# A change to a kernel

A Trainium2 kernel in raw Bass. Each change is traced through the code before it is run; then its result is given, and at the end why.

## The inputs

The reference program's inputs, by name, type and shape:

~~~text
x: float32 [4, 1024, 512]
cond_2048: float32 [4, 1024]
cond_1024: float32 [4, 512]
L0_cond_norm1_g: float32 [512]
L0_cond_norm1_b: float32 [512]
L0_cond_norm2_g: float32 [512]
L0_cond_norm2_b: float32 [512]
L0_cond_Wx: float32 [1024, 512]
L0_cond_bx: float32 [1024]
L0_cond_Wz: float32 [1024, 512]
L0_cond_bz: float32 [1024]
L0_cond_Wf: float32 [512, 1024]
L0_cond_bf: float32 [512]
L0_cond_Wada: float32 [1536, 1024]
L0_cond_bada: float32 [1536]
L0_cond_Wc1: float32 [1024, 1024]
L0_cond_bc1: float32 [1024]
L0_cond_Wc2: float32 [1024, 1024]
L0_cond_bc2: float32 [1024]
L0_cond_Wdbc1: float32 [96, 1024]
L0_cond_Wdt1: float32 [1024, 64]
L0_cond_bdt1: float32 [1024]
L0_cond_Alog1: float32 [1024, 16]
L0_cond_Dp1: float32 [1024]
L0_cond_Wdbc2: float32 [96, 1024]
L0_cond_Wdt2: float32 [1024, 64]
L0_cond_bdt2: float32 [1024]
L0_cond_Alog2: float32 [1024, 16]
L0_cond_Dp2: float32 [1024]
~~~

## The kernel

This version passes the check below. Parts that the changes do not touch are left out, as marked.

~~~python
import math
import concourse.bass as bass
from concourse import mybir
from contextlib import ExitStack
fp32 = mybir.dt.float32
ALU = mybir.AluOpType
ACT = mybir.ActivationFunctionType
B, S, D, E, N, R = 4, 1024, 512, 1024, 16, 64
P = 128
TC = 512
NC = B * S // TC
DT = D // P
ET = E // P
KE = E // P
TB = TC // P
RD = R + 2 * N
# ... lines 17 to 19 left out
NU = 2 * B * ET
def setup_kernel(nc, t, scratch):
    with ExitStack() as ctx:
        def sb(name, shape):
            return ctx.enter_context(nc.sbuf_tensor(name, shape, fp32))
        def sem(name):
            return ctx.enter_context(nc.semaphore(name))
# ... lines 27 to 29 left out
        wz = sb("wz", [P, KE, D])
# ... lines 31 to 54 left out
        ps = [ctx.enter_context(nc.psum_tensor(f"ps{i}", [P, TC], fp32)) for i in range(8)]
# ... lines 56 to 82 left out
        def _(sp):
# ... lines 84 to 113 left out
            for f in range(NF):
# ... lines 115 to 119 left out
                if f in (1, 2):
                    half = slice((f - 1) * KE // 2, f * KE // 2)
# ... lines 122 to 142 left out
        def _(pool):
# ... lines 144 to 153 left out
            with pool.Fori(0, NC // 2) as b:
                for k in range(2):
# ... lines 156 to 162 left out
                    for j in range(TB):
                        last = nc.gpsimd.tensor_tensor(xsk[:, j, :], xin[:, k, j, :], bfb[:], ALU.add)
# ... lines 165 to 223 left out
        def _(dve):
# ... lines 225 to 243 left out
            nc.vector.tensor_tensor(rows[:, 6, :], ps[7][0:B, :], rows[:, 6, :], ALU.add).then_inc(row_step, 1)
            dve.wait_ge(gs_in, 16)
            def normalise(c, b, k):
                for half in range(2):
                    for j in range(TB):
                        if half == 0 and j == 0:
                            dve.wait_ge(x_in[k], 16 * (b + 1))
                        if half == 1:
                            dve.wait_ge(x1_ready, TB * c + j + 1)
                        nc.vector.bn_stats(st[:, j, :], xin[:, k, j, :]).then_inc(stats_step, 1)
                    dve.wait_ge(stats_step, 16 * c + 8 * half + TB)
# ... lines 255 to 257 left out
                    dve.wait_ge(stats_step, 16 * c + 8 * half + 8)
                    nc.vector.tensor_scalar(ve[:], mv[:, :, 1], EPS, None, ALU.add).then_inc(ve_ready, 1)
                    if half == 0:
                        for j in range(TB):
                            nc.vector.scalar_tensor_tensor(out=xin[:, k, j, :], in0=xin[:, k, j, :], scalar=mv[:, j, 0:1],
                                                           in1=gain[:], op0=ALU.subtract, op1=ALU.mult).then_inc(n1_ready, 1)
                        dve.wait_ge(rs_ready, 2 * c + 1)
                        for j in range(TB):
                            dve.wait_ge(n1_ready, TB * c + j + 1)
                            nc.vector.scalar_tensor_tensor(out=xin[:, k, j, :], in0=xin[:, k, j, :], scalar=rs[:, j:j + 1],
                                                           in1=shift[:], op0=ALU.mult, op1=ALU.add).then_inc(x1_ready, 1)
                    else:
                        dve.wait_ge(rs_ready, 2 * c + 2)
                        for j in range(TB):
                            nc.vector.tensor_scalar(xn2[:, bass.ds(TB * c + j, 1), :], xin[:, k, j, :], mv[:, j, 0:1],
                                                    rs[:, j:j + 1], ALU.subtract, ALU.mult).then_inc(n2_ready, 1)
            with dve.Fori(0, NC // 2) as b:
# ... lines 275 to 280 left out
            nc.vector.tensor_copy(wproj[:, 1].rearrange("p a r -> p (a r)"), ps[6][:, 0:DT * RD]).then_inc(proj_ready[1], 1)
            nc.vector.tensor_copy(dbias[:, 1:2], ps[6][0:RD, DT * RD:DT * RD + 1]).then_inc(proj_ready[1], 1)
            dve.wait_ge(proj_ready[1], 2)
            dve.wait_ge(bcz_ready, NF)
            nc.vector.tensor_scalar(par[:, 0, :, PBX], par[:, 0, :, PBX], -LOW, None, ALU.add).then_inc(par_ready, 1)
            nc.vector.tensor_tensor(par[:, :, :, PZD], par[:, :, :, PBZ], par[:, :, :, PDP],
                                    ALU.mult).then_inc(par_ready, 1)
            for c in range(NC):
# ... lines 289 to 291 left out
                nc.vector.tensor_scalar(dbo[:, 1, :], ps[c % 2][0:RD, :], dbias[:, 1:2], None,
                                        ALU.add).then_inc(dbo_ready[1], 1)
        @block.tensor
        def _(pe):
            def modulate():
                pe.wait_ge(silu_ready, 1)
                pe.wait_ge(wada_in, 32)
                for m in range(2):
                    for k in range(KE):
                        last = nc.tensor.matmul(ps[6 + m][0:B, :], ct[:, k * B:(k + 1) * B], wada[:, k, m * D:(m + 1) * D],
                                                start=(k == 0), stop=(k == KE - 1))
                    last.then_inc(ada_mm, 1)
                pe.wait_ge(row_step, 1)
                for k in range(KE):
                    last = nc.tensor.matmul(ps[7][0:B, :], ct[:, k * B:(k + 1) * B], wada[:, k, 2 * D:3 * D],
                                            start=(k == 0), stop=(k == KE - 1))
                last.then_inc(ada_mm, 1)
            def transposed(f):
# ... lines 310 to 313 left out
                for k in range(DT):
                    last = nc.tensor.matmul(ps[2 + f % 2][:, k * P:(k + 1) * P], wcz[:, f % 2, k * P:(k + 1) * P],
                                            ident[:], start=True, stop=True, is_transpose=True)
                for k in range(DT):
# ... lines 318 to 321 left out
                last = nc.tensor.matmul(ps[5 + d][0:RD, DT * RD:DT * RD + 1], wdbc[:, d, e, :],
                                        par[:, d, e, PBZ:PBZ + 1], start=False, stop=(e == ET - 1),
                                        skip_group_check=True)
                last.then_inc(wczt_mm, 1)
            def transpose_tokens(c, d):
                pe.wait_ge(n2_ready, TB * (c + 1))
                if c + d > 0:
                    pe.wait_ge(xnt_ready, DT * c + d)
                for j in range(TB):
                    last = nc.tensor.matmul(ps[7][:, j * P:(j + 1) * P], xn2[:, TB * c + j, d * P:(d + 1) * P],
                                            ident[:], start=True, stop=True, is_transpose=True)
                last.then_inc(xnt_mm, 1)
            def project(d, c, bank):
                for k in range(DT):
                    last = nc.tensor.matmul(bank[0:RD, :], wproj[:, d, k, :], xn_tile(c, k),
                                            start=(k == 0), stop=(k == DT - 1))
                last.then_inc(dbc_mm[d], 1)
            pe.wait_ge(wz_in, 16)
            pe.wait_ge(id_ready, 2)
            for f in range(NF + 1):
# ... lines 342 to 347 left out
                for k in range(KE):
                    if f < NF:
                        last = nc.tensor.matmul(ps[f % 2][:], wct[:, f % 2, k, :], wz[:, k, :],
                                                start=(k == 0), stop=(k == KE - 1))
                        if k == KE - 1:
                            last.then_inc(fold_mm, 1)
# ... lines 354 to 361 left out
                if f < NF:
                    for k in range(KE):
                        last = nc.tensor.matmul(ps[4][:, f:f + 1], wct[:, f % 2, k, :], bz[:, k:k + 1],
                                                start=(k == 0), stop=(k == KE - 1), skip_group_check=True)
                    last.then_inc(bias_mm, 1)
                if f >= FX:
                    c = f - FX
                    pe.wait_ge(proj_ready[0], 2)
                    pe.wait_ge(xnt_ready, DT * (c + 1))
                    if c >= 1:
                        pe.wait_ge(dbo_ready[0], c)
                    project(0, c, ps[5])
            pe.wait_ge(wcz_ready, NF)
            pe.wait_ge(proj_ready[1], 2)
            for c in range(NC):
                if c >= 2:
                    pe.wait_ge(dbo_ready[1], c - 1)
                project(1, c, ps[c % 2])
# ... lines 380 to 383 left out
HR = 4
DR = 3
BR = 3
# ... lines 387 to 389 left out
def before(kinds, q):
    return sum(KINDS.count(x) * (q // N) + KINDS[:q % N].count(x) for x in kinds)
POOLED = [q for q in range(NU * N) if kind(q) != "A"]
TURNED = [q for q in range(NU * N) if kind(q) == "A"]
def inflow_step(i):
    return max(POOLED[i - DR] + 1, POOLED[i] // N * N - 2)
INFLOWS_AT = {q: [i for i in range(DR, len(POOLED)) if inflow_step(i) == q] for q in range(NU * N)}
def ssm_kernel(nc, t, scratch):
    with ExitStack() as ctx:
        def sb(name, shape):
            return ctx.enter_context(nc.sbuf_tensor(name, shape, fp32))
        def sem(name):
            return ctx.enter_context(nc.semaphore(name))
        ident, par = t["ident"], t["par_sb"]
        cres = sb("cres", [P, N, S])
        bst = sb("bst", [P, BR, S])
        dbu = sb("dbu", [P, DR, S])
        hbuf = sb("hbuf", [P, HR, S])
        xn = sb("xn", [P, 2, DT, TC])
        dl = sb("dl", [KD, S])
        delta, du = (sb(n, [P, 2, S]) for n in ("delta", "du"))
        soft, ud, yrd, silu, ybuf, dec, dut = (sb(n, [P, S]) for n in (
            "soft", "ud", "yrd", "silu", "ybuf", "dec", "dut"))
        abuf = sb("abuf", [P, 2, S])
        bt = sb("bt", [P, 2, ET, N])
        wf = sb("wf", [P, ET, D])
        wz = sb("wzs", [P, 2, D])
        wdt = sb("wdt", [KD, 2, P])
        wx = sb("wx", [P, D])
        skip, xres, gateb = (sb(n, [P, D]) for n in ("skip", "xres", "gateb"))
        y = ctx.enter_context(nc.psum_tensor("y", [P, S], fp32))
        slot = [ctx.enter_context(nc.psum_tensor(f"slot{i}", [P, S], fp32)) for i in range(2)]
# ... lines 422 to 428 stand in the diff
        turned, bt_mm, dut_mm, scaled, bt_ready, dut_ready = (sem(n) for n in (
            "turned", "bt_mm", "dut_mm", "scaled", "bt_ready", "dut_ready"))
        ones_ready, dps_mm, z_mm, mx_mm, ytr_mm, ud_mm, summed, proj_mm = (sem(n) for n in (
            "ones_ready", "dps_mm", "z_mm", "mx_mm", "ytr_mm", "ud_mm", "summed", "proj_mm"))
        soft_step, soft_ready, ud_ready, decay_ready, y_read, sig_step, sig_ready = (sem(n) for n in (
            "soft_step", "soft_ready", "ud_ready", "decay_ready", "y_read", "sig_step", "sig_ready"))
        delta_ready, du_ready, scanned, dve_prod, silu_ready, gated, proj_read = (sem(n) for n in (
            "delta_ready", "du_ready", "scanned", "dve_prod", "silu_ready", "gated", "proj_read"))
        pool_b, pool_prod, res_step, out_ready = (sem(n) for n in ("pool_b", "pool_prod", "res_step", "out_ready"))
        block = ctx.enter_context(nc.Block())
        TAIL = (B - 1) * ET
# ... lines 440 to 443 left out
        def pair(k):
            return k // (2 * ET) * ET + k % ET
        def half(h):
            return slice(h * TC, (h + 1) * TC)
# ... lines 448 to 455 left out
        def projection_of(k):
            return (k // (2 * ET) - 1) * ET + k % ET if gates(k) and k >= 2 * ET else None
        def wait_scanned_out(eng, q):
            if kind(q) == "V":
                eng.wait_ge(dve_prod, before("V", q + 1))
            else:
                eng.wait_ge(scanned, q + 1)
        def wait_product(eng, q):
            if kind(q) == "V":
                eng.wait_ge(dve_prod, before("V", q + 1))
# ... lines 466 to 485 stand in the diff
                sp.dma_start(wz[:, k % 2, :], scratch["wz"][wtile(k)]).then_inc(unit_in[k % 2], 16)
                sp.dma_start(wdt[:, k % 2, :], t["wdtT"][wtile(k)]).then_inc(unit_in[k % 2], 16)
            def load_dl(g):
                for h in range(2):
                    sp.dma_start(dl[0:R, half(h)], scratch["dl"][g % 2, g // 2 * 2 + h]).then_inc(dl_in, 16)
                sp.dma_start(dl[R:R + N, :], scratch["bc"][g % 2, g // 2, 0:N, :]).then_inc(dl_in, 16)
            def load_tokens(b, h):
                sp.dma_start(xn[:, h], scratch["xn"][2 * b + h]).then_inc(xn_in[h], 16)
            def load_b(i):
                q = POOLED[i]
                g = q // SEQ
                sp.dma_start(bst[:, i % BR, :],
                             scratch["bc"][g % 2, g // 2, q % N, :].partition_broadcast(P)).then_inc(b_in[i % BR], 16)
            def load_c(g, n):
                sp.dma_start(cres[:, n, :],
                             scratch["bc"][g % 2, g // 2, N + n, :].partition_broadcast(P)).then_inc(c_in[n], 16)
# ... lines 502 to 517 stand in the diff
            def load_gated(i, landed):
                sp.dma_start(yp_tile(i), scratch["yg"][i // ET].rearrange("e p t -> p e t")[
                    :, :, i % ET * P:(i % ET + 1) * P]).then_inc(landed, 16)
            def store_gated(k):
                sp.wait_ge(gated, 2 * pair(k) + 2)
                sp.dma_start(scratch["yg"][k // (2 * ET), k % ET], ybuf[:]).then_inc(yg_out, 16)
# ... lines 524 to 529 stand in the diff
            for h in range(2):
# ... lines 531 to 541 stand in the diff
                block_before = projection_of(k - 1) if k > 0 else None
                for c in range(N):
                    q = N * k + c
                    if kind(q) != "A" and before("VP", q) + BR < len(POOLED):
# ... lines 546 to 551 stand in the diff
                    if c == 0 and backward(k) and e == ET - 1 and k + 1 < NU:
                        for h in range(2):
                            sp.wait_ge(z_mm, 2 * k + h + 1)
# ... lines 555 to 562 stand in the diff
                        sp.dma_start(wx[:], t["wxT"][e]).then_inc(wx_in, 16)
                    if c == 5 and k > 0 and not backward(k - 1):
                        sp.wait_ge(y_read, k)
                        sp.dma_start(scratch["yf"][pair(k - 1)], yrd[:]).then_inc(y_out, 16)
                    if c == 5 and k > 0 and has_mx(k - 1) and not backward(k - 1):
                        sp.wait_ge(silu_ready, 2 * mx_index(k - 1) + 2)
                        sp.dma_start(scratch["si"][pair(k - 1)], silu[:]).then_inc(si_out, 16)
                    if c == 6 and e == ET - 2 and k + 2 < NU:
                        sp.wait_ge(dps_mm, 2 * (k + 2))
                        load_dl((k + 2) // ET)
                    if c == 6 and block_before is not None:
                        store_result(block_before)
                    if c == 10 and gates(k):
                        store_gated(k - 1)
                        if backward(k):
                            sp.wait_ge(si_out, 16 * (ET - 1) * (b + 1))
                            sp.dma_start(silu[:], scratch["si"][pair(k)]).then_inc(si_in, 16)
# ... lines 580 to 590 stand in the diff
                        wait_product(sp, q - 5)
                        load_c(k // ET + 1, c - 5)
# ... lines 593 to 616 stand in the diff
            def delta_product(k):
                pe.wait_ge(unit_in[k % 2], 32 * (k // 2 + 1))
                pe.wait_ge(dl_in, 48 * (k // ET + 1))
                for h in range(2):
                    if k >= 2 and has_mx(k - 2):
                        pe.wait_ge(silu_ready, 2 * mx_index(k - 2) + h + 1)
                    elif k >= 2 and h == 0 and projection_of(k - 2) is not None:
                        pe.wait_ge(proj_read, projection_of(k - 2) + 1)
                    elif k >= 1:
                        pe.wait_ge(dut_ready, 2 * k - 1 + h)
                    nc.tensor.matmul(mb[h][:], wdt[:, k % 2, :], dl[:, half(h)], start=True, stop=True).then_inc(dps_mm, 1)
            def z_part(k, h, ks):
                if 0 in ks:
                    pe.wait_ge(xn_in[h], 16 * (k // (2 * ET) + 1))
                    if k > 0 and gates(k - 1):
                        pe.wait_ge(gated, 2 * pair(k - 2) + h + 1)
                    else:
                        pe.wait_ge(delta_ready, 2 * k + h + 1)
                for i in ks:
                    last = nc.tensor.matmul(mb[h][:], wz[:, k % 2, i * P:(i + 1) * P], xn[:, h, i, :],
                                            start=(i == 0), stop=(i == DT - 1))
                if DT - 1 in ks:
                    last.then_inc(z_mm, 1)
            def mx_part(k, h, ks):
                if 0 in ks:
                    pe.wait_ge(wx_in, 16 * (mx_index(k) + 1))
                    pe.wait_ge(dut_ready, 2 * (k + 1) + h + 1)
                for i in ks:
                    last = nc.tensor.matmul(mb[h][:], wx[:, i * P:(i + 1) * P], xn[:, h, i, :],
                                            start=(i == 0), stop=(i == DT - 1))
                if DT - 1 in ks:
                    last.then_inc(mx_mm, 1)
            def skip_terms(k):
                pe.wait_ge(ud_ready, 2 * k + 2)
                if k > 0:
                    pe.wait_ge(y_read, k)
                for j in range(ET):
                    last = nc.tensor.matmul(y[:, j * P:(j + 1) * P], ud[:, j * P:(j + 1) * P], ident[:],
                                            start=(j % TB == 0), stop=False, is_transpose=True, skip_group_check=True)
                last.then_inc(ud_mm, 1)
            def sum_chunk(q):
                wait_product(pe, q)
                for j in range(ET):
                    last = nc.tensor.matmul(y[:, j * P:(j + 1) * P], hbuf[:, q % HR, j * P:(j + 1) * P], ident[:],
                                            start=False, stop=(q % N == N - 1), is_transpose=True,
                                            skip_group_check=True)
                last.then_inc(summed, 1)
            def turn_inflow(q):
                a = before("A", q)
                pe.wait_ge(scaled, 2 * (a + 1))
                wait_scanned_out(pe, q - 2)
                for j in range(ET):
                    last = nc.tensor.matmul(slot[q % 2][:, j * P:(j + 1) * P], abuf[:, a % 2, j * P:(j + 1) * P],
                                            ident[:], start=True, stop=True, is_transpose=True)
                last.then_inc(turned, 1)
            def turn_b(g):
                pe.wait_ge(du_ready, 2 * ET * g + 1)
                pe.wait_ge(dl_in, 48 * (g + 1))
                for j in range(ET):
                    last = nc.tensor.matmul(mb[0][:, j * N:(j + 1) * N], dl[R:R + N, j * P:(j + 1) * P],
                                            ident[R:R + N, R:R + N], start=True, stop=True, is_transpose=True)
                last.then_inc(bt_mm, 1)
            def turn_du(k, h):
                pe.wait_ge(du_ready, 2 * k + h + 1)
                if h == 0 and k % ET == 0:
                    pe.wait_ge(bt_ready, k // ET + 1)
                for j in range(TB):
                    last = nc.tensor.matmul(mb[h][:, j * P:(j + 1) * P],
                                            du[:, k % 2, (TB * h + j) * P:(TB * h + j + 1) * P], ident[:],
                                            start=True, stop=True, is_transpose=True)
                last.then_inc(dut_mm, 1)
# ... lines 688 to 708 stand in the diff
            def project(i, bank, es):
                if 0 in es:
                    wait_loaded(pe, i)
                    pe.wait_ge(wf_in, 16)
                for e in es:
# ... lines 714 to 725 stand in the diff
                z_part(0, h, range(DT))
            turn_b(0)
            for h in range(2):
                turn_du(0, h)
            for k in range(NU):
                e, zs = k % ET, z_step(k)
                new_b = (k + 1) % ET == 0
                for c in range(N):
                    q = N * k + c
                    if kind(q) == "A":
                        turn_inflow(q)
                    if c == 3:
                        if k + 1 < NU:
# ... lines 739 to 742 left out
                    if c == 0 and k > 0 and has_mx(k - 1):
                        mx_part(k - 1, 1, range(2, DT))
                    if c == 0 and k > 0 and projection_of(k - 1) is not None:
                        project(projection_of(k - 1), mb[0], range(ET // 2, ET))
                    if c == 7 and gates(k):
                        transpose_y(k - 1)
                    if k + 1 < NU:
                        if zs <= c < zs + 4:
                            z_part(k + 1, (c - zs) // 2, range((c - zs) % 2 * 2, (c - zs) % 2 * 2 + 2))
                        if c == zs + 4 and new_b:
                            turn_b((k + 1) // ET)
                        if c == (zs + 5 if new_b else zs + 4):
                            turn_du(k + 1, 0)
                        if c == zs + 6:
# ... lines 757 to 774 stand in the diff
            def softplus_start(k):
                if k > 0:
                    act.wait_ge(delta_ready, 2 * k)
                if k >= 2 and has_mx(k - 2):
                    act.wait_ge(silu_ready, 2 * mx_index(k - 2) + 2)
                for h in range(2):
                    act.wait_ge(dps_mm, 2 * k + h + 1)
                    nc.scalar.activation(soft[:, half(h)], mb[h][:], ACT.Abs).then_inc(soft_step, 1)
                act.wait_ge(soft_step, 3 * k + 2)
                nc.scalar.activation(soft[:], soft[:], ACT.Exp, scale=-1.0).then_inc(soft_step, 1)
            def softplus_end(k):
                act.wait_ge(soft_step, 3 * k + 3)
                nc.scalar.activation(soft[:], soft[:], ACT.Ln, bias=1.0).then_inc(soft_ready, 1)
            def skip_half(k, h):
                f = wtile(k)
                act.wait_ge(z_mm, 2 * k + h + 1)
                if k > 0:
                    act.wait_ge(ud_mm, k)
                nc.scalar.activation(ud[:, half(h)], mb[h][:], ACT.Identity, scale=par[:, f // ET, f % ET, PDP:PDP + 1],
                                     bias=par[:, f // ET, f % ET, PZD:PZD + 1]).then_inc(ud_ready, 1)
            def sigmoid_half(k, h):
                i = 2 * mx_index(k) + h
                act.wait_ge(mx_mm, i + 1)
                nc.scalar.activation(soft[:, half(h)], mb[h][:], ACT.Relu,
                                     bias=par[:, 0, k % ET, PBX:PBX + 1]).then_inc(sig_step, 1)
                act.wait_ge(sig_step, 3 * i + 1)
                nc.scalar.activation(soft[:, half(h)], soft[:, half(h)], ACT.Exp, scale=-1.0).then_inc(sig_step, 1)
                act.wait_ge(sig_step, 3 * i + 2)
                nc.scalar.activation(soft[:, half(h)], soft[:, half(h)], ACT.Ln, scale=math.exp(-LOW),
                                     bias=1.0).then_inc(sig_step, 1)
                act.wait_ge(sig_step, 3 * i + 3)
                nc.scalar.activation(soft[:, half(h)], soft[:, half(h)], ACT.Exp, scale=-1.0).then_inc(sig_ready, 1)
            def copy_y(k):
                act.wait_ge(summed, N * (k + 1))
                if k > 0 and backward(k - 1):
                    act.wait_ge(ytr_mm, 2 * pair(k - 1) + 2)
                elif k > 0:
                    act.wait_ge(y_out, 16 * (pair(k - 1) + 1))
                nc.scalar.activation(yrd[:], y[:], ACT.Copy).then_inc(y_read, 1)
            def scale_half(q, h):
                a, g, n = before("A", q), q // SEQ, q % N
                act.wait_ge(dut_ready, 2 * (q // N) + h + 1)
# ... lines 817 to 819 left out
                for j in range(TB * h, TB * h + TB):
                    last = nc.scalar.activation(abuf[:, a % 2, j * P:(j + 1) * P], dut[:, j * P:(j + 1) * P],
                                                ACT.Copy, scale=bt[:, g % 2, j, n:n + 1])
                last.then_inc(scaled, 1)
            def copy_bt(g):
                act.wait_ge(bt_mm, g + 1)
                nc.scalar.activation(bt[:, g % 2].rearrange("p e n -> p (e n)"), mb[0][:, 0:ET * N],
                                     ACT.Copy).then_inc(bt_ready, 1)
            def copy_dut(k, h):
                act.wait_ge(dut_mm, 2 * k + h + 1)
                if k > 0:
                    act.wait_ge(scaled, len(SCALE_STEPS) * k - 1 + h)
                nc.scalar.activation(dut[:, half(h)], mb[h][:], ACT.Copy).then_inc(dut_ready, 1)
# ... lines 833 to 839 left out
            for k in range(NU):
                f, zs = wtile(k), z_step(k)
                new_b = (k + 1) % ET == 0
                for c in range(N):
# ... lines 844 to 846 left out
                    if kind(q) == "A":
                        if before("A", q) > 0:
                            act.wait_ge(scanned, TURNED[before("A", q) - 1] + 1)
                        decays = dec[:]
                    else:
                        if q >= 2:
                            wait_scanned_out(act, q - 2)
                        decays = slot[q % 2][:]
                    nc.scalar.activation(decays, delta[:, k % 2, :], ACT.Exp,
                                         scale=par[:, f // ET, f % ET, PA + c:PA + c + 1]).then_inc(decay_ready, 1)
# ... lines 857 to 862 left out
                    if k + 1 < NU:
# ... lines 864 to 877 left out
            copy_y(NU - 1)
        @block.gpsimd
        def _(pool):
            nc.gpsimd.memset(dl[R:KD, :], 1.0).then_inc(ones_ready, 1)
            def inflow(i):
                q = POOLED[i]
                k = q // N
                pool.wait_ge(b_in[i % BR], 16 * (i // BR + 1))
                pool.wait_ge(du_ready, 2 * k + 2)
                if i >= DR:
                    pool.wait_ge(scanned, POOLED[i - DR] + 1)
                nc.gpsimd.tensor_tensor(dbu[:, i % DR, :], bst[:, i % BR, :], du[:, k % 2, :], ALU.mult).then_inc(pool_b, 1)
            def product(q):
                pool.wait_ge(c_in[q % N], 16 * (q // SEQ + 1))
                pool.wait_ge(scanned, q + 1)
                nc.gpsimd.tensor_tensor(hbuf[:, q % HR, :], hbuf[:, q % HR, :], cres[:, q % N, :],
                                        ALU.mult).then_inc(pool_prod, 1)
            def finish_result(i):
                pool.wait_ge(proj_read, i + 1)
                pool.wait_ge(gate_in, 16 * (i // ET + 1))
                nc.gpsimd.tensor_tensor(skip_tile(i), skip_tile(i), gateb[:], ALU.mult).then_inc(res_step, 1)
                pool.wait_ge(res_step, i + 1)
                wait_loaded(pool, i)
                nc.gpsimd.tensor_tensor(skip_tile(i), skip_tile(i), x_tile(i), ALU.add).then_inc(out_ready, 1)
            for i in range(DR):
                inflow(i)
            for k in range(NU):
                for c in range(N):
                    q = N * k + c
                    if q >= 1 and kind(q - 1) != "V":
                        product(q - 1)
                    for i in INFLOWS_AT[q]:
# ... lines 910 to 919 stand in the diff
                dve.wait_ge(soft_ready, k + 1)
                if k >= 2:
                    dve.wait_ge(decay_ready, N * (k - 1))
                for h in range(2):
                    nc.vector.scalar_tensor_tensor(out=delta[:, k % 2, half(h)], in0=mb[h][:], scalar=0.0,
                                                   in1=soft[:, half(h)], op0=ALU.max, op1=ALU.add).then_inc(delta_ready, 1)
            def inflow_half(k, h):
                f = wtile(k)
                dve.wait_ge(ud_ready, 2 * k + h + 1)
                dve.wait_ge(delta_ready, 2 * k + h + 1)
                if k >= 2:
                    dve.wait_ge(pool_b, before("VP", N * (k - 1)))
                    dve.wait_ge(dut_mm, 2 * (k - 1))
                nc.vector.scalar_tensor_tensor(out=du[:, k % 2, half(h)], in0=mb[h][:],
                                               scalar=par[:, f // ET, f % ET, PBZ:PBZ + 1],
                                               in1=delta[:, k % 2, half(h)], op0=ALU.add, op1=ALU.mult).then_inc(du_ready, 1)
            def silu_half(k, h):
# ... lines 937 to 939 left out
                    if stored > 0:
                        dve.wait_ge(si_out, 16 * stored)
                nc.vector.scalar_tensor_tensor(out=silu[:, half(h)], in0=mb[h][:],
                                               scalar=par[:, 1, k % ET, PBX:PBX + 1],
                                               in1=soft[:, half(h)], op0=ALU.add, op1=ALU.mult).then_inc(silu_ready, 1)
            def gate_y(k):
                b, e = k // (2 * ET), k % ET
                if e > 0:
# ... lines 948 to 958 stand in the diff
                nc.vector.tensor_tensor(skip_tile(i), bank[:], skip_tile(i), ALU.add).then_inc(proj_read, 1)
            finish_delta(0)
            for h in range(2):
                inflow_half(0, h)
            for k in range(NU):
                zs = z_step(k)
                step = -1 if backward(k) else 1
                for c in range(N):
                    q = N * k + c
                    dve.wait_ge(decay_ready, q + 1)
                    if kind(q) == "A":
                        dve.wait_ge(turned, before("A", q + 1))
                        decays, inflows = dec, slot[q % 2]
                    else:
                        dve.wait_ge(pool_b, before("VP", q + 1))
                        decays, inflows = slot[q % 2], dbu[:, before("VP", q) % DR, :]
                    if q >= HR:
                        dve.wait_ge(summed, q - HR + 1)
                    h = slot[q % 2] if kind(q) == "V" else hbuf[:, q % HR, :]
                    nc.vector.tensor_tensor_scan(h[:, ::step], decays[:, ::step], inflows[:, ::step], 0.0,
                                                 ALU.mult, ALU.add).then_inc(scanned, 1)
                    if kind(q) == "V":
                        dve.wait_ge(scanned, q + 1)
                        dve.wait_ge(c_in[c], 16 * (q // SEQ + 1))
                        nc.vector.tensor_tensor(hbuf[:, q % HR, :], slot[q % 2][:], cres[:, c, :],
                                                ALU.mult).then_inc(dve_prod, 1)
                    if c == 1 and k > 0:
                        if has_mx(k - 1):
                            silu_half(k - 1, 1)
                        if projection_of(k - 1) is not None:
# ... lines 989 to 1004 stand in the diff
            "gs": nc.dram_tensor("gs_s", (B, 2, D), fp32).ap(),
            "gate": nc.dram_tensor("gate_s", (B, D), fp32).ap(),
            "wz": nc.dram_tensor("wz_s", (2 * ET, P, D), fp32).ap(),
            "xn": nc.dram_tensor("xn_s", (NC, P, DT, TC), fp32).ap(),
            "dl": nc.dram_tensor("dl_s", (2, NC, R, TC), fp32).ap(),
            "bc": nc.dram_tensor("bc_s", (2, B, 2 * N, S), fp32).ap(),
            "xs": nc.dram_tensor("xs_s", (NC, P, TB, D), fp32).ap(),
            "yf": nc.dram_tensor("yf_s", (B * ET, P, S), fp32).ap(),
            "si": nc.dram_tensor("si_s", (B * ET, P, S), fp32).ap(),
            "yg": nc.dram_tensor("yg_s", (B, ET, P, S), fp32).ap(),
        }
        t["ident"] = ctx.enter_context(nc.sbuf_tensor("ident", [P, P], fp32))
        t["par_sb"] = ctx.enter_context(nc.sbuf_tensor("par", [P, 2, ET, NP_], fp32))
        setup_kernel(nc, t, scratch)
        ssm_kernel(nc, t, scratch)
def kernel(**inputs):
# ... lines 1021 to 1027 left out
    xc = x.reshape(NC, TB, P, D).transpose(0, 2, 1, 3)
# ... lines 1029 to 1032 left out
    arrays = {
        "x": np.concatenate([xc, xc[:2]]),
        "cT": tiles(a["cond_2048"].T).reshape(P, KE * B),
        "wadaT": tiles(a["Wada"].T),
        "g1": a["norm1_g"], "b1": a["norm1_b"], "bada": a["bada"], "bf": a["bf"],
        "g2": a["norm2_g"].reshape(DT, P).T, "b2": a["norm2_b"].reshape(DT, P).T,
# ... lines 1039 to 1045 left out
        "wxT": a["Wx"].reshape(ET, P, DT, P).transpose(0, 3, 2, 1).reshape(ET, P, D),
        "wfT": a["Wf"].T.reshape(ET, P, D),
# ... lines 1048 to 1055 left out
    t["out"] = nc.dram_tensor("out_t", (NC, P, TB, D), fp32, kind="ExternalOutput").ap()
    build(nc, t)
    got = run_bass_kernel_spmd(nc, [feed], core_ids=[0])
    return np.ascontiguousarray(got.results[0]["out_t"].transpose(0, 2, 1, 3).reshape(B, S, D))
~~~

## The check

Each version is built for the chip and then run in the instruction-level simulator with its race detector on. The run must end, and the outputs must be finite and agree with the reference within bounds. A version can fail by a data race, a semaphore race, a deadlock, NaN or inf, wrong values, a read of memory that it has not written, or a refusal by the build. The simulator fills memory that was never written with NaN and refuses most reads of bytes that still belong to an earlier tile.

## Change 1, to the kernel above

~~~diff
--- before.py
+++ after.py
@@ -422,7 +422,9 @@
         mb = [ctx.enter_context(nc.psum_tensor(f"mb{i}", [P, TC], fp32)) for i in range(2)]
         b_in = [sem(f"b_in{i}") for i in range(BR)]
         c_in = [sem(f"c_in{n}") for n in range(N)]
-        unit_in, xn_in, tail_in = ([sem(f"{n}{j}") for j in range(2)] for n in ("unit_in", "xn_in", "tail_in"))
+        unit_in, xn_in = ([sem(f"{n}{j}") for j in range(2)] for n in ("unit_in", "xn_in"))
+        rest_in, early_in, tile6_in, rest_step, rest_ready, tail_step, tail_ready = (sem(n) for n in (
+            "rest_in", "early_in", "tile6_in", "rest_step", "rest_ready", "tail_step", "tail_ready"))
         dl_in, wx_in, wf_in, yf_in, yp_in, gate_in, si_in = (sem(n) for n in (
             "dl_in", "wx_in", "wf_in", "yf_in", "yp_in", "gate_in", "si_in"))
         y_out, yg_out, out_out, si_out = (sem(n) for n in ("y_out", "yg_out", "out_out", "si_out"))
@@ -466,20 +468,28 @@
             else:
                 eng.wait_ge(pool_prod, before("PA", q + 1))
         def yp_tile(i):
-            if i > TAIL and (i - TAIL) % 2 == 1:
-                return dbu[:, 0, :].rearrange("p (e t) -> p e t", e=ET)
-            return ybuf[:].rearrange("p (e t) -> p e t", e=ET)
-        def yf_tile(k):
-            return ybuf[:] if k < NU - 1 else xn[:, 1, 0:2, :].rearrange("p a t -> p (a t)")
+            return (ybuf if i < TAIL - 1 else soft)[:].rearrange("p (e t) -> p e t", e=ET)
+        def gated_tile(e):
+            if e < DT:
+                return xn[:, e // 2, e % 2 * 2:e % 2 * 2 + 2, :].rearrange("p a t -> p (a t)")
+            return (delta[:, 0, :], du[:, 0, :], ud[:], ybuf[:])[e - DT]
         def skip_tile(i):
-            return skip[:] if i < TAIL else xn[:, 0, i % 2, :]
+            if i == TAIL - 1:
+                return wz[:, 0, :]
+            return skip[:] if i < TAIL else cres[:, i - TAIL, 0:D]
         def x_tile(i):
-            return xres[:] if i < TAIL else xn[:, 0, 2 + i % 2, :]
+            if i == TAIL - 1:
+                return wx[:]
+            return xres[:] if i < TAIL else cres[:, i - TAIL, D:2 * D]
+        def tail_bank(i):
+            j = i - TAIL
+            if j in (2, 3):
+                return slot[1][:, half(j - 2)]
+            if j in (4, 5):
+                return y[:, half(j - 4)]
+            return mb[j % 2][:]
         def wait_loaded(eng, i):
-            if i < TAIL:
-                eng.wait_ge(yp_in, 48 * (i + 1))
-            else:
-                eng.wait_ge(tail_in[i % 2], 48 * ((i - TAIL) // 2 + 1))
+            eng.wait_ge(yp_in, 48 * (i + 1))
         @block.sync
         def _(sp):
             def load_weights(k):
@@ -502,16 +512,14 @@
             def load_gate(b):
                 sp.dma_start(gateb[:], scratch["gate"][b].partition_broadcast(P)).then_inc(gate_in, 16)
             def load_forward_y(k):
-                if k == NU - 1:
-                    sp.wait_ge(z_mm, 2 * k + 2)
-                elif projection_of(k) is not None:
+                if k < NU - 1 and projection_of(k) is not None:
                     sp.wait_ge(proj_mm, projection_of(k) + 1)
-                elif k >= 2 * ET:
+                elif 2 * ET <= k < NU - 1:
                     sp.wait_ge(proj_mm, projection_of(k - ET) + 1)
                 if pair(k) > 0:
                     sp.wait_ge(yg_out, 16 * pair(k))
                 sp.wait_ge(y_out, 16 * (pair(k) + 1))
-                sp.dma_start(yf_tile(k), scratch["yf"][pair(k)]).then_inc(yf_in, 16)
+                sp.dma_start(ybuf[:], scratch["yf"][pair(k)]).then_inc(yf_in, 16)
             def load_outcome(i, landed):
                 sp.dma_start(skip_tile(i), scratch["xs"][i // TB, :, i % TB, :]).then_inc(landed, 16)
                 sp.dma_start(x_tile(i), t["x"][i // TB, :, i % TB, :]).then_inc(landed, 16)
@@ -524,6 +532,10 @@
             def store_result(i):
                 sp.wait_ge(out_ready, i + 1)
                 sp.dma_start(t["out"][i // TB, :, i % TB, :], skip_tile(i)).then_inc(out_out, 16)
+            def load_last_gated(e):
+                k = NU - ET + e
+                sp.wait_ge(yg_out, 16 * (pair(k) + 1))
+                sp.dma_start(gated_tile(e), scratch["yg"][B - 1, e]).then_inc(early_in if e < ET - 2 else tile6_in, 16)
             load_weights(0)
             sp.wait_ge(ones_ready, 1)
             load_dl(0)
@@ -531,11 +543,8 @@
                 load_tokens(0, h)
             for i in range(BR):
                 load_b(i)
-            for n in range(N):
-                load_c(0, n)
+                load_c(0, i)
             load_weights(1)
-            sp.dma_start(wf[:], t["wfT"].rearrange("e p d -> p e d")).then_inc(wf_in, 16)
-            load_gate(0)
             for k in range(NU):
                 b, e = k // (2 * ET), k % ET
                 block_now = projection_of(k)
@@ -546,6 +555,11 @@
                         i = before("VP", q)
                         sp.wait_ge(pool_b, i + 1)
                         load_b(i + BR)
+                    if k == 0 and c + BR < N:
+                        load_c(0, c + BR)
+                    if k == ET and c == 0:
+                        sp.dma_start(wf[:], t["wfT"].rearrange("e p d -> p e d")).then_inc(wf_in, 16)
+                        load_gate(0)
                     if c == 0 and k + 2 < NU:
                         sp.wait_ge(z_mm, 2 * k + 2)
                         load_weights(k + 2)
@@ -555,8 +569,26 @@
                             load_tokens(b + 1, h)
                     if c == 3 and gates(k):
                         load_forward_y(k - 1)
-                    if c == 12 and k == NU - 1:
+                    if k == NU - 1 and c == 0:
+                        sp.wait_ge(z_mm, 2 * k + 2)
+                        sp.wait_ge(mx_mm, 2 * B * ET)
+                        load_outcome(block_now, yp_in)
+                        load_gated(block_now, yp_in)
+                        sp.wait_ge(decay_ready, N * k)
+                        sp.wait_ge(pool_b, before("VP", N * k))
+                        sp.wait_ge(dut_mm, 2 * k)
+                        for tile in range(ET - 2):
+                            load_last_gated(tile)
+                    if k == NU - 1 and c == 12:
+                        store_result(block_now)
+                        load_gate(B - 1)
+                        sp.wait_ge(ud_mm, NU)
+                        load_last_gated(ET - 2)
                         load_forward_y(k)
+                    if k == NU - 1 and c >= ET:
+                        wait_product(sp, q - ET)
+                        sp.dma_start(skip_tile(TAIL + c - ET), scratch["xs"][NC - 2 + (c - ET) // TB, :, c % TB, :]).then_inc(rest_in, 16)
+                        sp.dma_start(x_tile(TAIL + c - ET), t["x"][NC - 2 + (c - ET) // TB, :, c % TB, :]).then_inc(rest_in, 16)
                     if c == 3 and has_mx(k):
                         if mx_index(k) > 0:
                             sp.wait_ge(mx_mm, 2 * mx_index(k))
@@ -580,11 +612,11 @@
                     if c == 10 and k % (2 * ET) == 0 and k > 2 * ET:
                         sp.wait_ge(out_ready, ET * (b - 1))
                         load_gate(b - 1)
-                    if c == 11 and block_now is not None:
+                    if c == 11 and block_now is not None and k < NU - 1:
                         if block_now > 0:
                             sp.wait_ge(out_out, 16 * block_now)
                         load_outcome(block_now, yp_in)
-                    if c == 13 and block_now is not None:
+                    if c == 13 and block_now is not None and k < NU - 1:
                         sp.wait_ge(yg_out, 16 * (pair(k - 1) + 1))
                         load_gated(block_now, yp_in)
                     if e == ET - 1 and k + 1 < NU and c >= 5:
@@ -593,24 +625,12 @@
                     if e == 0 and k >= ET and c < 5:
                         wait_product(sp, q - 5)
                         load_c(k // ET, N - 5 + c)
-            store_result(TAIL - 1)
-            load_gate(B - 1)
-            store_gated(NU - 1)
             for i in range(TAIL, B * ET):
-                if i > TAIL + 1:
-                    sp.wait_ge(out_out, 16 * (i - 1))
-                    sp.wait_ge(out_ready, i - 1)
-                load_outcome(i, tail_in[i % 2])
-                if i > TAIL + 1:
-                    sp.wait_ge(proj_mm, i - 1)
-                sp.wait_ge(yg_out, 16 * B * ET)
-                load_gated(i, tail_in[i % 2])
-                if i > TAIL:
-                    store_result(i - 1)
-            store_result(B * ET - 1)
+                sp.wait_ge(tail_ready, i - TAIL + 1)
+                sp.dma_start(t["out"][i // TB, :, i % TB, :], x_tile(i)).then_inc(out_out, 16)
             sp.wait_ge(out_out, 16 * B * ET)
             sp.wait_ge(y_out, 16 * B * ET)
-            sp.wait_ge(yg_out, 16 * B * ET)
+            sp.wait_ge(yg_out, 16 * (B * ET - 1))
             sp.wait_ge(si_out, 16 * B * (ET - 1))
         @block.tensor
         def _(pe):
@@ -688,21 +708,21 @@
             def transpose_y(k):
                 pe.wait_ge(y_read, k + 1)
                 pe.wait_ge(yf_in, 16 * (pair(k) + 1))
-                yf = yf_tile(k)
                 for h in range(2):
                     if k + 2 < NU:
                         pe.wait_ge(delta_ready, 2 * (k + 2) + h + 1)
-                    elif h == 0:
+                    elif k == NU - 2 and h == 0:
                         pe.wait_ge(proj_read, projection_of(k) + 1)
                     elif k == NU - 2:
-                        pe.wait_ge(dut_ready, 2 * (k + 1) + 2)
+                        pe.wait_ge(proj_read, projection_of(k + 1) + 1)
                     else:
-                        pe.wait_ge(gated, 2 * pair(k - 1) + 2)
+                        pe.wait_ge(scanned, NU * N - 1)
+                    bank = mb[h] if k < NU - 1 else slot[0][:, half(h)]
                     for j in range(TB):
-                        nc.tensor.matmul(mb[h][:, j * P:(j + 1) * P], yrd[:, (TB * h + j) * P:(TB * h + j + 1) * P],
+                        nc.tensor.matmul(bank[:, j * P:(j + 1) * P], yrd[:, (TB * h + j) * P:(TB * h + j + 1) * P],
                                          ident[:], start=(j == 0), stop=False, is_transpose=True, skip_group_check=True)
                     for j in range(TB):
-                        last = nc.tensor.matmul(mb[h][:, j * P:(j + 1) * P], yf[:, (TB * h + j) * P:(TB * h + j + 1) * P],
+                        last = nc.tensor.matmul(bank[:, j * P:(j + 1) * P], ybuf[:, (TB * h + j) * P:(TB * h + j + 1) * P],
                                                 ident[:], start=False, stop=(j == TB - 1), is_transpose=True,
                                                 skip_group_check=True)
                     last.then_inc(ytr_mm, 1)
@@ -714,12 +734,28 @@
                     last = nc.tensor.matmul(bank[:], yp_tile(i)[:, e, :], wf[:, e, :], start=(e == 0), stop=(e == ET - 1))
                 if ET - 1 in es:
                     last.then_inc(proj_mm, 1)
-            def start_projection(k):
-                if k + 1 < NU:
-                    pe.wait_ge(dut_ready, 2 * (k + 1) + 1)
-                else:
-                    pe.wait_ge(gated, 2 * pair(k - 1) + 1)
-                project(projection_of(k), mb[0], range(0, ET // 2))
+            def project_last(i, es):
+                j = i - TAIL
+                if 0 in es:
+                    pe.wait_ge(early_in, 16 * (ET - 2))
+                    if j < 2:
+                        pe.wait_ge(gated, 2 * pair(NU - 2) + j + 1)
+                    elif j < 4:
+                        pe.wait_ge(dve_prod, before("V", NU * N))
+                        pe.wait_ge(scanned, NU * N)
+                    elif j < 6:
+                        pe.wait_ge(y_read, NU)
+                    else:
+                        pe.wait_ge(proj_read, i - 5)
+                if ET - 2 in es:
+                    pe.wait_ge(tile6_in, 16)
+                if ET - 1 in es:
+                    pe.wait_ge(gated, 2 * B * ET)
+                for e in es:
+                    last = nc.tensor.matmul(tail_bank(i), gated_tile(e)[:, j * P:(j + 1) * P], wf[:, e, :],
+                                            start=(e == 0), stop=(e == ET - 1))
+                if ET - 1 in es:
+                    last.then_inc(proj_mm, 1)
             pe.wait_ge(ones_ready, 1)
             delta_product(0)
             for h in range(2):
@@ -757,18 +793,26 @@
                             turn_du(k + 1, 1)
                     if has_mx(k) and c >= 13:
                         mx_part(k, (c - 13) // 2, range((c - 13) % 2 * 2, (c - 13) % 2 * 2 + 2))
-                    if c == 15 and projection_of(k) is not None:
-                        start_projection(k)
+                    if c == 15 and projection_of(k) is not None and k + 1 < NU:
+                        pe.wait_ge(dut_ready, 2 * (k + 1) + 1)
+                        project(projection_of(k), mb[0], range(0, ET // 2))
+                    if k == NU - 1 and 1 <= c <= 4:
+                        project(projection_of(k), mb[1], range(2 * (c - 1), 2 * c))
+                    if k == NU - 1 and 9 <= c <= 14:
+                        for i in range(TAIL, TAIL + 2):
+                            project_last(i, (c - 9,))
+                    if k == NU - 1 and c == 15:
+                        for i in range(TAIL, TAIL + 2):
+                            project_last(i, (ET - 2,))
             for q in range(NU * N - 3, NU * N):
                 sum_chunk(q)
-            project(projection_of(NU - 1), mb[0], range(ET // 2, ET))
+            project_last(TAIL + 2, range(ET - 1))
             transpose_y(NU - 1)
-            for i in range(TAIL, B * ET):
-                if i - TAIL < 2:
-                    pe.wait_ge(gated, 2 * B * ET)
-                else:
-                    pe.wait_ge(proj_read, i - 1)
-                project(i, mb[i % 2], range(ET))
+            project_last(TAIL + 3, range(ET - 1))
+            for i in range(TAIL, TAIL + 4):
+                project_last(i, (ET - 1,))
+            for i in range(TAIL + 4, B * ET):
+                project_last(i, range(ET))
         @block.scalar
         def _(act):
             nc.scalar.preload_act_table_set("natural_log_exp_and_others")
@@ -910,10 +954,16 @@
                         inflow(i)
                     if c == 3 and k > 0 and projection_of(k - 1) is not None:
                         finish_result(projection_of(k - 1))
+                    if c == 7 and k == NU - 1:
+                        finish_result(projection_of(k))
             if kind(N - 1) != "V":
                 product(NU * N - 1)
-            for i in range(TAIL - 1, B * ET):
-                finish_result(i)
+            pool.wait_ge(gate_in, 16 * B)
+            pool.wait_ge(rest_in, 32 * ET)
+            for i in range(TAIL, B * ET):
+                nc.gpsimd.tensor_tensor(skip_tile(i), skip_tile(i), gateb[:], ALU.mult).then_inc(rest_step, 1)
+                pool.wait_ge(rest_step, i - TAIL + 1)
+                nc.gpsimd.tensor_tensor(skip_tile(i), skip_tile(i), x_tile(i), ALU.add).then_inc(rest_ready, 1)
         @block.vector
         def _(dve):
             def finish_delta(k):
@@ -948,11 +998,10 @@
                     dve.wait_ge(si_in, 16 * ((ET - 1) * b + e))
                 else:
                     dve.wait_ge(silu_ready, 2 * mx_index(k) + 2)
-                if k == NU - 1:
-                    dve.wait_ge(proj_mm, projection_of(k) + 1)
                 for h in range(2):
+                    bank = mb[h][:] if k < NU - 1 else slot[0][:, half(h)]
                     dve.wait_ge(ytr_mm, 2 * pair(k) + h + 1)
-                    nc.vector.tensor_tensor(ybuf[:, half(h)], mb[h][:], silu[:, half(h)], ALU.mult).then_inc(gated, 1)
+                    nc.vector.tensor_tensor(ybuf[:, half(h)], bank, silu[:, half(h)], ALU.mult).then_inc(gated, 1)
             def read_projection(i, bank):
                 dve.wait_ge(proj_mm, i + 1)
                 wait_loaded(dve, i)
@@ -989,16 +1038,21 @@
                             read_projection(projection_of(k - 1), mb[0])
                     if c == 5 and k + 1 < NU:
                         finish_delta(k + 1)
+                    if c == 5 and k == NU - 1:
+                        read_projection(projection_of(k), mb[1])
                     if c == 7 and gates(k):
                         gate_y(k - 1)
                     if c in (zs + 2, zs + 4) and k + 1 < NU:
                         inflow_half(k + 1, (c - zs - 2) // 2)
                     if c == 15 and has_mx(k):
                         silu_half(k, 0)
-            read_projection(TAIL - 1, mb[0])
             gate_y(NU - 1)
             for i in range(TAIL, B * ET):
-                read_projection(i, mb[i % 2])
+                dve.wait_ge(proj_mm, i + 1)
+                dve.wait_ge(rest_ready, i - TAIL + 1)
+                nc.vector.tensor_tensor(x_tile(i), tail_bank(i), gateb[:], ALU.mult).then_inc(proj_read, 1)
+                dve.wait_ge(proj_read, i + 1)
+                nc.vector.tensor_tensor(x_tile(i), x_tile(i), skip_tile(i), ALU.add).then_inc(tail_ready, 1)
 def build(nc, t):
     with ExitStack() as ctx:
         scratch = {
~~~

### Trace

1. Diff in order.
 - Semaphores: `tail_in` goes; `rest_in`, `early_in`, `tile6_in`, `rest_step`, `rest_ready`, `tail_step`, `tail_ready` come.
 - Tiles: block 23 uses `soft`, `wz[:, 0]`, `wx`; blocks 24..31 use `cres[:, 0..7]`; gated tiles use `xn`, `delta[:, 0]`, `du[:, 0]`, `ud`, `ybuf`. Banks: `mb`, `slot[1]`, `y`. `wait_loaded` uses `yp_in` only.
 - Sync: `load_forward_y` always fills `ybuf`; first `load_c`, `wf` and gate loads move; block 23's loads move to k=63, c=0; the tail's skip and x loads move to c>=8; the last `yg` store goes.
 - Tensor: `transpose_y(63)` goes to `slot[0]`; block 23 goes to `mb[1]` at c=1..4; `project_last` is new.
 - Pool: `finish_result(23)` moves to c=7; skip*gate+x is precomputed.
 - Vector: block 23 is read at c=5; a new final pair of operations.

2. Constants: ET=8, NU=64, TAIL=24, DT=4. `projection_of(62)`=2*8+6=22, `projection_of(63)`=23. `pair(62)`=30, `pair(63)`=31.

3. Initial `cres` loads. Is a product starved? n=0..2 load before the loop; step c of k=0 loads c+3. Sync at a pooled step c waits for that step's inflow, which requires scans only up to an earlier pooled step. Products up to there need c loads already issued. `wf` and gate 0 at k=8 precede the first projection at k=16. No cycle.

4. Is `soft` free for block 23? Sync waits `z_mm` 128. `z_part(63, h)` waits `gated` 59 and 60, which follow `ytr_mm` of `transpose_y(61)`, which waits `delta_ready` 127 and 128. `finish_delta(63)` is the last reader of `soft`. `wz[:, 0]` and `wx` are free by `z_mm` 128 and `mx_mm` 64. These bytes are safe.

5. Gated tiles 0..5: `decay_ready` 1008 closes `delta[:, 0]`, `pool_b` and `dut_mm` 126 close `du[:, 0]`, and `z_mm`/`mx_mm` close `xn`. `yg_out` must reach 16*30; pair 29 is stored at k=62, c=10. Tile 6 waits `ud_mm` 64 and `yg_out` 16*31, with the store of pair 30 at k=63, c=10. Tile 7 is `ybuf`, written by `gate_y(63)`, and tensor waits `gated` 64.

6. Does block 23's early load disturb block 22's count? Block 22's loads are issued at k=62: `load_outcome` at c=11 (32) and `load_gated` at c=13 (16), all on `yp_in`. Their waits are `eng.wait_ge(yp_in, 48 * (i + 1))` = 48*23 = 1104: tensor at k=62, c=15, vector at k=63, c=1, pool at k=63, c=3. Block 23 now issues `load_outcome(block_now, yp_in)` and `load_gated(block_now, yp_in)` at k=63, c=0, adding up to 48 to the same semaphore.

7. What orders those new increments after a 1104 wait? Before the change, block 23's loads stood at c=11 and c=13 behind `sp.wait_ge(out_out, 16 * block_now)`, that is 16*23. Store 22 follows `out_ready` 23, and `finish_result(22)` has waited 1104. That guard is excluded by `k < NU - 1`. The new block waits only `z_mm` 128 and `mx_mm` 64. `z_part(63)` is issued by tensor before c=15 of k=62, hence before its 1104 wait; `mx_mm` ended long before.

8. Does the `load_b` wait at step 1008 close it? It asks for an inflow whose pool step is `max(POOLED[i-3]+1, 1006)`. The visible needs include scans near 1006, and of tensor's counts scan 1005 itself waits only for `summed` 1002. Tensor's projection of block 22 stands at step 1007, so that wait can pass without it. Sync's later `decay_ready` 1008 comes after block 23's first three DMAs. No printed wait has sync issue after 1104 is observed.

9. Counts: before block 22's `load_gated` lands, `yp_in` can be 1056+32=1088. Partial or complete increments from block 23's outcome loads can lift it past 1104. The Trainium skill's DMA page says two DMAs in flight on one semaphore can satisfy a wait before the first has landed, and completion is not FIFO per issuing engine. So `project(22)` could read a partly loaded `ybuf`. This is a semaphore race whatever the usual timing: the issue of 22 and 23 is only three steps apart.

10. `mb[1]` at k=63, c=1: is `copy_dut(63, 1)` finished reading? `project(23, mb[1], ...)` has no `dut_ready` 128 wait of its own. An earlier turned inflow, or `sum_chunk`'s route through `decay_ready`, may order it; the step tables and those scalar lines are left out. This remains undecided.

11. `transpose_y(62)` waits `proj_read` 23 for `mb[0]` and 24 for `mb[1]`; vector reads block 23 at c=5, before `gate_y(62)` at c=7. The first `project_last` calls wait `gated` 61 and 62. Tensor at c=15 waits for tile 6; sync at c=12 needs `out_ready` 24, produced by pool at c=7. No cycle appears.

12. Final banks: `slot[1]` follows all scans and V products; `transpose_y(63)` follows `sum_chunk(1022)` and 1023 scans, so `slot[0]` is free; `y` follows `y_read` 64. Blocks 30 and 31 wait `proj_read` 25 and 26, releasing `mb[0]` and `mb[1]`.

13. `cres[:, j]` is overwritten after `wait_product(sp, q - 8)`, with c=8 giving j=0 and c=15 giving j=7. `load_gate(3)` follows `out_ready` 24. Pool waits all 256 of `rest_in`, and vector waits `rest_ready` before overwriting `x_tile`. The algebra proj*gate + (skip*gate+x) is unchanged. All operands of the pool operations are in SBUF.

14. The handoffs traced for the new tail hold, but moving block 23's loads to c=0, ahead of `store_result(22)` and without the `out_out` guard, lets block 23's increments meet block 22's waits on `yp_in`. That is expected to be reported first, ahead of the undecided `mb[1]` question. Forecast: semaphore race, with some doubt because left-out lines might add an ordering.

Verdict before the run: it fails with a semaphore race (chance of passing: 22 in 100).

### Result

The version failed with a semaphore race.

~~~text
SemaphoreRace: SP (I-3957) increments semaphore 180:yp_in from 1104 to 1120 and is not ordered after PE (I-20613)'s wait for it >= 1104, which can be met by SP (I-3945) (incremented it to 1072), SP (I-3946) (incremented it to 1088), SP (I-3950) (incremented it to 1104) and also by SP (I-3946) (incremented it to 1088), SP (I-3950) (incremented it to 1104) and this update: on hardware the wait may pass after either.
~~~

## Trying a fix

Steps 6 to 9 found this fault: I-3945, I-3946 and I-3950 are block 22's loads, and I-3957 is block 23's first, lifting `yp_in` past 1104. The repair orders it after those counted increments. Likewise lost for `mb[1]`: `transpose_y`'s `dut_ready` wait, which step 10 left undecided; `project(23)` needs it.

~~~diff
--- before.py
+++ after.py
@@ -573,4 +573,5 @@
                         sp.wait_ge(z_mm, 2 * k + 2)
                         sp.wait_ge(mx_mm, 2 * B * ET)
+                        sp.wait_ge(yp_in, 48 * block_now)
                         load_outcome(block_now, yp_in)
                         load_gated(block_now, yp_in)
@@ -798,4 +799,5 @@
                         project(projection_of(k), mb[0], range(0, ET // 2))
                     if k == NU - 1 and 1 <= c <= 4:
+                        pe.wait_ge(dut_ready, 2 * NU)
                         project(projection_of(k), mb[1], range(2 * (c - 1), 2 * c))
                     if k == NU - 1 and 9 <= c <= 14:
~~~

`yp_in` can reach 1104 only when all three loads of block 22 are complete, so block 23's increments follow every increment that the waits of PE, DVE and Pool count. Those loads are issued already, so sync cannot deadlock there. The `dut_ready` wait asks for 128, the full count, likely reached from unit 62's work; that rests on left-out scalar lines. A further fault in the reused tail tiles or banks remains the main risk. Chance of passing: 80 in 100.

The patched version passed the check.

The run confirms that the new `yp_in` wait removes the reported race; the patched version was not run on a chip. It cures the fault: three loads must land before block 23's first is issued. It gives up the overlap of the two blocks' loads. That `project(23)` "needs" the `dut_ready` wait is a guess at left-out scalar lines, tested by no run alone; one wait at `c == 1` would do for the four.

## Why change 1 failed

An increment that a wait did not count is safe when it is ordered after the wait, or after the increments that the wait counted. Before the change the `out_ready` 23 wait of `store_result(22)`, ahead of the loads and repeated by the `out_out` guard, gave the first; the repair gives the second. By the Trainium skill's DMA page a shared count can fill before the earlier DMA has landed, so a chip can be harmed: `project(22)` may read an incomplete `ybuf`. A chip was not run.

The trace in hindsight. The forecast was right. Steps 6 to 9 decided it, and they hold. The message settles the doubt left in step 14 about a hidden ordering: none existed. Step 8 rests on the left-out `kind`, since its `load_b` wait exists only if step 1008 is pooled. Step 10's doubt about `mb[1]` rested on left-out scalar lines and is not settled by the message; the patched version asks for `dut_ready` 128 before `project(23, mb[1], ...)`, so it does not have that gap. Whether the failing version lacked the ordering was not run.

To carry over. When DMA loads move earlier on a semaphore that an older group still uses, check that their issue is ordered after every wait on the older group's total or after the increments that make up that total, above all when a removed condition carried the guard that did this.
